# A change to a kernel

A Trainium2 kernel in raw Bass. Each change is traced through the code before it is run; then its result is given, and at the end why.

## The inputs

From the reference program:

~~~python
kernel_name = 'mk_xattn_ffn_d1_seqx_r8_05dd63'
~~~

The reference program's inputs, by name, type and shape:

~~~text
x: float32 [4, 256, 128]
ctx_1024: float32 [4, 256, 128]
mask_BxS2_bf1: bool [4, 256]
L0_xattn_g_x: float32 [128]
L0_xattn_b_x: float32 [128]
L0_xattn_g_l: float32 [128]
L0_xattn_b_l: float32 [128]
L0_xattn_Wq: float32 [128, 1024]
L0_xattn_Wkv: float32 [128, 2048]
L0_xattn_Wout: float32 [1024, 128]
L0_xattn_g_o: float32 [128]
L0_xattn_b_o: float32 [128]
L0_ffn_centroids: float32 [64, 128]
L0_ffn_expert_biases: float32 [64]
L0_ffn_Ws_up: float32 [128, 64]
L0_ffn_Ws_down: float32 [64, 128]
L0_ffn_W_up: float32 [64, 128, 64]
L0_ffn_W_down: float32 [64, 64, 128]
~~~

## The kernel

This version passes the check below. Parts that the changes do not touch are left out, as marked.

~~~python
import math
from contextlib import ExitStack
import concourse.bass as bass
from concourse import mybir
F32 = mybir.dt.float32
F32R = mybir.dt.float32r
F16 = mybir.dt.float16
U8 = mybir.dt.uint8
I32 = mybir.dt.int32
ALU = mybir.AluOpType
ACT = mybir.ActivationFunctionType
AX_X = mybir.AxisListType.X
P = 128
# ... lines 14 to 17 left out
LEAST = -3.0e38
RANGE16 = 4096.0
LN_RANGE16 = math.log(RANGE16)
def xattn_moe(nc, x, ctx_in, mask, g_x, b_x, g_l, b_l, wq, wkv, wout, g_o, b_o,
              centroids, expert_biases, ws_up, ws_down, w_up, w_down, out):
    B, S, D = x.shape
    T = B * S
    NT = T // P
    KEYS = 2 * S
    KT = KEYS // P
    QT = S // P
    DH = 64
    INNER = wq.shape[1]
    PAIRS = INNER // (2 * DH)
    SCALE = DH ** -0.5
    E, _, FF = w_up.shape
    FT = E * FF // P
    TILES = 2 * QT
# ... lines 36 to 38 left out
    with stack:
        def sem(name):
            return stack.enter_context(nc.semaphore(name))
        def lay(offset, specs):
            made = []
            for name, shape, dt in specs:
                size = 4 if dt in (F32, F32R) else 2 if dt == F16 else 1
                for n in shape[1:]:
                    size *= n
                made.append(nc.alloc_sbuf_tensor_at(name, shape, dt, offset=offset))
                offset += (size + 31) // 32 * 32
            return made, offset
        base = (nc.sbuf_base + 31) // 32 * 32
        (ident, one16, ident16, zeros16, cols, stats, mv, rs, shift, tmp, pick16, ones, range_v, neg_max, p_bias, ln_range, p_sum, p_rinv,
         ), top = lay(base, [
# ... lines 54 to 56 left out
            ("pick16", [P, E], F16), ("ones", [P, P], F32), ("range_v", [P, 8], F32),
            ("neg_max", [P, TILES], F32), ("p_bias", [P, TILES], F32), ("ln_range", [P, 1], F32), ("p_sum", [P, 2, TILES], F32),
# ... lines 59 to 67 stand in the diff
            ("p16", [P, TILES, 2, KEYS], F16),
# ... lines 69 to 79 stand in the diff
        (squares,), _ = lay(v_base, [("squares", [P, INNER], F32)])
        print("slack", nc.sbuf_top - 2 * E * FF * 4 - raw_base)
        assert raw_base <= nc.sbuf_top - 2 * E * FF * 4
        raw_base = (nc.sbuf_top - 2 * E * FF * 4) // 32 * 32
        (wq_s, wkv_s, wv_hi, wv_lo, mask_u8), end1 = lay(raw_base, [
            ("wq_s", [P, INNER], F32), ("wkv_s", [P, 2 * INNER], F32),
            ("wv_hi", [P, INNER], F32R), ("wv_lo", [P, INNER], F32R),
            ("mask_u8", [P, B, S], U8),
        ])
# ... lines 89 to 101 left out
        (outT,), _ = lay(h_base, [("outT", [P, T], F32)])
# ... lines 103 to 107 left out
        LAST = FT - LEAD
# ... lines 109 to 117 left out
        (sel16, h_hi, h_lo, cwT16, wd_hi, wd_lo, wu_hi, wu_lo, wsu_hi, wsu_lo, xf_hi, xf_lo), end3 = lay(step_base, [
# ... lines 119 to 121 left out
            ("wsu_hi", [P, FF], F32R), ("wsu_lo", [P, FF], F32R),
            ("xf_hi", [P, T], F32R), ("xf_lo", [P, T], F32R),
# ... lines 124 to 144 stand in the diff
        spread_at = {3 * n: CLOSING + 2 + n for n in range(FT - 3 - CLOSING)}
        spread_at[3 * len(spread_at) + 2] = FT - 1
        closing = []
        for n, item in enumerate(halves):
# ... lines 149 to 152 left out
        for what, tile, half in closing:
# ... lines 154 to 163 left out
        s_wq, s_wk, s_wv, s_wo = sem("s_wq"), sem("s_wk"), sem("s_wv"), sem("s_wo")
        s_late = sem("s_late")
# ... lines 166 to 168 left out
        s_pool = sem("s_pool")
        s_dve = sem("s_dve")
        s_table = sem("s_table")
# ... lines 172 to 181 stand in the diff
        s_held = sem("s_held")
        s_score, s_masked, s_exp = sem("s_score"), sem("s_masked"), sem("s_exp")
# ... lines 184 to 186 left out
        s_av, s_rb, s_rbsb, s_ao, s_wout, s_woscaled = (sem("s_av"), sem("s_rb"), sem("s_rbsb"), sem("s_ao"), sem("s_wout"),
                                                       sem("s_woscaled"))
        s_q, s_qhi, s_qlo = sem("s_q"), sem("s_qhi"), sem("s_qlo")
        s_outT, s_outTt, s_d2 = sem("s_outT"), sem("s_outTt"), sem("s_d2")
# ... lines 191 to 206 left out
        def row(v):
            return v.rearrange("(a d) -> a d", a=1)
# ... lines 209 to 213 left out
        def _(sp):
# ... lines 215 to 223 left out
            for i, v in enumerate((g_x, b_x, g_l, b_l)):
                sp.dma_start(cols[:, i:i + 1], col(v)).then_inc(s_cols, 16)
            sp.dma_start(wo_s[:, :, :], wout.rearrange("(r p) d -> p r d", p=P)).then_inc(s_wo, 16)
            sp.dma_start(mask_u8[:, :, :],
                         mask.rearrange("(o b) s -> o b s", o=1).broadcast_to([P, B, S])).then_inc(s_mask, 16)
            def load_experts(part):
# ... lines 230 to 232 left out
                sp.dma_start(wdn_s[:, bass.ds(part * (FT // PAIRS), FT // PAIRS), :],
                             w_down[bass.ds(part * (E // PAIRS), E // PAIRS), :, :]
                             .rearrange("(t two) f d -> (two f) t d", two=2)).then_inc(s_wdn, 16)
            def turn_p(i, t):
# ... lines 237 to 260 stand in the diff
                             y_out[:, 4 * half:4 * half + 4, :]).then_inc(s_out, 16)
            sp.wait_ge(s_out, 32)
        LATE = 16 * 7
        @block.gpsimd
        def _(pool):
            pool.memset(ident[:, :], 0.0).then_inc(s_pool, 1)
# ... lines 267 to 273 stand in the diff
            pool.wait_ge(s_pool, 3)
            for m, fill in ((ident, 1.0), (one16, 1.0), (ident16, 1.0 / RANGE16)):
                pool.affine_select(out=m[:, :], in_=m[:, :], compare_op=ALU.not_equal, fill=fill,
                                   base=0, pattern=[[-1, P]], channel_multiplier=1).then_inc(s_pool, 1)
            pool.wait_ge(s_pick, 1)
            for part in range(2):
                pool.affine_select(out=pick16[:, :], in_=pick16[:, :], compare_op=ALU.not_equal,
                                   fill=1.0 / RANGE16, base=-part * E, pattern=[[-1, E]],
                                   channel_multiplier=1).then_inc(s_pick, 1)
                pool.wait_ge(s_pick, part + 2)
# ... lines 284 to 289 stand in the diff
                    .then_inc(s_kvlo, 1)
            pool.wait_ge(s_wo, 16)
            pool.wait_ge(s_range, 3)
            pool.tensor_scalar(wo_s[:, :, :], wo_s[:, :, :], range_v[:, 7:8], None, ALU.mult).then_inc(s_woscaled, 1)
            def split(i, t):
                pool.wait_ge(s_exp, i * TILES + t + 1)
# ... lines 296 to 299 left out
                pool.tensor_tensor(p16[:, t, 1, :], prob[:, t, :], p16[:, t, 0, :], ALU.subtract).then_inc(s_plo, 1)
            for i in range(STEPS):
                for t in range(DMA_TILES):
                    split(i, t)
# ... lines 304 to 310 stand in the diff
            pool.tensor_tensor(wsu_lo[:, :], wsu[:, :], wsu_hi[:, :].bitcast(F32), ALU.subtract).then_inc(s_sw, 1)
            pool.tensor_tensor(wsd_lo[:, :], wsd[:, :], wsd_hi[:, :].bitcast(F32), ALU.subtract).then_inc(s_sw, 1)
# ... lines 313 to 328 left out
            pool.wait_ge(s_wup, 16 * PAIRS)
            pool.wait_ge(s_wdn, 16 * PAIRS)
# ... lines 331 to 347 left out
            for f in range(LAST, FT):
                pool.tensor_copy(last_wd_hi[:, f - LAST, :], wdn_s[:, f, :]).then_inc(s_pchain, 1)
                pool.wait_ge(s_pchain, FT + f + 1)
                pool.tensor_tensor(last_wd_lo[:, f - LAST, :], wdn_s[:, f, :],
# ... lines 352 to 376 stand in the diff
                for q in range(QT):
                    j = b // 2 * NT + 4 + b % 2 * QT + q
# ... lines 379 to 389 stand in the diff
                    act.activation(kvT[:, b, part * S:(part + 1) * S],
# ... lines 391 to 407 stand in the diff
            act.wait_ge(s_squares, 1)
            act.activation(squares[:, 0:4], cols[:, :], ACT.Square, accum_out=range_v[:, 1:2]).then_inc(s_squares, 1)
# ... lines 410 to 418 stand in the diff
                    act.wait_ge(s_plo, (i - 1) * DMA_TILES + t + 1)
                elif i:
# ... lines 421 to 425 left out
            def shift_range(i, t):
                act.wait_ge(s_masked, i * TILES + t + 2)
                if i:
                    act.wait_ge(s_exp, (i - 1) * TILES + t + 2)
                act.activation(p_bias[:, t:t + 2], neg_max[:, t:t + 2], ACT.Identity, bias=ln_range[:, 0:1])\
                    .then_inc(s_bias, 1)
            def last_high(i):
# ... lines 433 to 445 stand in the diff
                        act.wait_ge(s_range, 3)
# ... lines 447 to 474 stand in the diff
                shift_range(i, 2)
                exp(i, 2)
# ... lines 477 to 483 stand in the diff
            def fill_selector(half):
                cut = slice(half * E // 2, (half + 1) * E // 2)
                act.activation(sel16[:, cut, :], pick16[:, cut].unsqueeze(2).broadcast_to([P, E // 2, FF]),
                               ACT.Copy).then_inc(s_sel, 1)
# ... lines 488 to 493 left out
            def xf_high(half):
                act.wait_ge(s_xfT, half + 1)
                act.activation(xf_hi[:, half * 512:(half + 1) * 512], xfT[:, half * 512:(half + 1) * 512],
                               ACT.Copy).then_inc(s_xfhi, 1)
# ... lines 498 to 515 left out
            def shared_high():
                act.wait_ge(s_ssilu, 1)
                act.activation(h_hi[0:FF, 1, :], hs[:, :], ACT.Copy).then_inc(s_shi, 1)
# ... lines 519 to 522 left out
            def h_high(f, u, guard=True):
# ... lines 524 to 526 left out
                act.activation(h_hi[:, u, :], h_all[:, bass.ds(f * T, T)], ACT.Copy).then_inc(s_hhi, 1)
# ... lines 528 to 547 left out
            for f in range(LAST, FT):
# ... lines 549 to 551 left out
                act.activation(last_hi[:, f - LAST, :], h[:, f, :], ACT.Copy).then_inc(s_hhi, 1)
# ... lines 553 to 555 left out
            act.activation(yT[:, 512:1024], ps[:, Y_BANK + 1, :], ACT.Copy).then_inc(s_yT[1], 1)
        @block.tensor
        def _(pe):
            def three(o, a_hi, a_lo, b_hi, b_lo, start=True, stop=True):
                skip = not (start and stop)
# ... lines 561 to 574 stand in the diff
                if b >= 2:
                    pe.wait_ge(s_kvT, 2 * (b - 1))
                for j in range(KT):
# ... lines 578 to 608 stand in the diff
            pe.wait_ge(s_range, 2)
            for what, n in OPENING:
                if what == "v":
                    b, j, half = n // (2 * KT), n // 2 % KT, n % 2
                    if n % (2 * KT) == 0:
                        pe.wait_ge(s_kvlo, b + 1)
                    if v_before(n) is not None:
                        pe.wait_ge(s_vlo, v_before(n) + 1)
                    cut = slice(half * 512, (half + 1) * 512)
                    three(ps[:, v_bank(n), :], kv_hi[:, b, j * P:(j + 1) * P],
# ... lines 619 to 639 stand in the diff
                if i:
                    pe.wait_ge(s_ao, i)
                terms = [(j, v, p) for v, p in ((0, 0), (0, 1), (1, 0)) for j in range(KT)]
                for n, (j, v, p) in enumerate(terms):
                    for head in range(2):
                        cut = slice(head * DH, (head + 1) * DH)
                        mm = pe.matmul(ps[cut, AV_BANK, 0:S],
                                       v16[:, b * KT + j, v, pair * P + head * DH:pair * P + (head + 1) * DH],
                                       pT[:, i % 2, head, p * KT + j, :, :].rearrange("p q c -> p (q c)"),
                                       start=(n == 0), stop=(n == len(terms) - 1), skip_group_check=True)
# ... lines 650 to 662 stand in the diff
            def turn_last(i):
                pe.wait_ge(s_exp, (i + 1) * TILES)
                if i:
                    pe.wait_ge(s_lastTlo, i)
                for j in range(KT):
                    mm = pe.transpose(ps[:, TURN_BANK, j * P:(j + 1) * P], prob[:, LAST_TILE, j * P:(j + 1) * P],
                                      ident[:, :])
# ... lines 670 to 678 stand in the diff
                    at = (4 * half + j) * P
                    mm = pe.transpose(ps[:, bank, j * P:(j + 1) * P], outT[:, at:at + P], ident[:, :])
# ... lines 681 to 715 stand in the diff
            turn_out(1, TURN_BANK)
            def turn_input(half):
                pe.wait_ge(s_xh, half + 1)
                for j in range(4):
                    mm = pe.transpose(ps[:, 4 + half, j * P:(j + 1) * P], xh[:, 4 * half + j, :], ident[:, :])
                mm.then_inc(s_xhT, 1)
            def affinities(half):
# ... lines 723 to 725 left out
                for j in range(4):
                    at = (4 * half + j) * P
                    mm = pe.matmul(ps[:, 6 + half, j * E:(j + 1) * E], xfT[:, at:at + P], centT[:, :],
                                   start=True, stop=True)
                mm.then_inc(s_aff, 1)
            def shared_up(half):
                cut = slice(half * 512, (half + 1) * 512)
                return three(ps[0:FF, Y_BANK + half, :], wsu_hi[:, :], wsu_lo[:, :],
                             xf_hi[:, cut], xf_lo[:, cut])
            def up_half(u, half, hi=wu_hi, lo=wu_lo):
                cut = slice(half * 512, (half + 1) * 512)
# ... lines 737 to 756 left out
            def spread(f, guard=True):
# ... lines 758 to 760 left out
                for half in range(2):
                    mm = pe.matmul(ps[:, CW_BANK + half, :], w, cwT16[:, half * 512:(half + 1) * 512],
                                   start=True, stop=True)
                mm.then_inc(s_cwb, 1)
            def down_half(half, w_hi, w_lo, h_hi, h_lo):
                return three(ps[:, Y_BANK + half, :], w_hi, w_lo, h_hi, h_lo, start=False, stop=False)
            def down(f, u):
                pe.wait_ge(s_hlo, f + 1)
                pe.wait_ge(s_wd, f + 1)
                for half in range(2):
                    cut = slice(half * 512, (half + 1) * 512)
                    mm = down_half(half, wd_hi[:, u, :], wd_lo[:, u, :], h_hi[:, u, cut], h_lo[:, u, cut])
                mm.then_inc(s_down, 1)
            for f in range(2, LEAD):
                if f == LEAD - 2:
# ... lines 776 to 781 left out
                    mm.then_inc(s_cwt, 1)
# ... lines 783 to 808 left out
            for what, f, half in closing:
# ... lines 810 to 812 left out
                elif what == "up":
# ... lines 814 to 817 left out
                    if half == 1:
                        mm.then_inc(s_u, 1)
                else:
# ... lines 821 to 829 left out
                    if f < LAST and half == 1:
                        mm.then_inc(s_down, 1)
                    if f == FT - 1:
                        mm.then_inc(s_last, 1)
            for g in range(2):
# ... lines 835 to 838 left out
                mm.then_inc(s_yt, 1)
        @block.vector
        def _(dve):
# ... lines 842 to 873 left out
            def spread_of(half):
                at = half * NT
# ... lines 876 to 882 left out
            def normalise_half(half):
                at = half * NT
# ... lines 885 to 895 left out
            def split_tokens(b):
                dve.wait_ge(s_kvT, 2 * (b + 1))
                dve.tensor_copy(kv_hi[:, b, :], kvT[:, b, :]).then_inc(s_kvhi, 1)
                if b >= B // 2:
                    return
# ... lines 901 to 912 stand in the diff
                dve.tensor_copy(range_v[:, 2:4], ps[:, OUT_BANK, 0:2]).then_inc(s_range, 1)
# ... lines 914 to 931 left out
            token_moments(1)
# ... lines 933 to 939 stand in the diff
                dve.wait_ge(s_score, i * TILES + t + 1)
# ... lines 941 to 948 stand in the diff
                if i >= 2:
                    dve.wait_ge(s_rb, i - 1)
                dve.reciprocal(p_rinv[:, i % 2, :], p_sum[:, i % 2, :]).then_inc(s_rinv, 1)
            def take_inverse(i):
# ... lines 953 to 976 stand in the diff
                    dve.wait_ge(s_vhi, n + 1)
                    here = (slice(None), n // 2, slice(n % 2 * 512, (n % 2 + 1) * 512))
# ... lines 979 to 990 stand in the diff
                        dve.tensor_scalar(mask_add[:, :, 0:S], mask_u8[:, :, :], -MASKED, MASKED, ALU.mult, ALU.add)\
# ... lines 992 to 999 stand in the diff
                    dve.wait_ge(s_outTt, half + 1)
                    moments(turned[half], 4 * n)
# ... lines 1002 to 1005 left out
            def centre_and_gain(half):
                n = 2 * half
                dve.wait_ge(s_late, LATE)
# ... lines 1009 to 1028 left out
            for i in range(1, STEPS):
                if i >= 3:
# ... lines 1031 to 1042 stand in the diff
            take_inverse(STEPS - 2)
            invert(STEPS - 1)
            last_low(STEPS - 1)
# ... lines 1046 to 1054 left out
            dve.tensor_copy(centT[:, :], ps[:, AV_BANK, 0:E]).then_inc(s_centT, 1)
# ... lines 1056 to 1062 left out
            def take(half):
                rows = slice(4 * half, 4 * half + 4)
                if half == 1:
                    cut = slice(half * 512, (half + 1) * 512)
# ... lines 1067 to 1163 left out
~~~

## The check

Each version is built for the chip and then run in the instruction-level simulator with its race detector on. The run must end, and the outputs must be finite and agree with the reference within bounds. A version can fail by a data race, a semaphore race, a deadlock, NaN or inf, wrong values, a read of memory that it has not written, or a refusal by the build. The simulator fills memory that was never written with NaN and refuses most reads of bytes that still belong to an earlier tile.

## Change 1, to the kernel above

~~~diff
--- before.py
+++ after.py
@@ -59,9 +59,8 @@
             ("p_rinv", [P, 2, TILES], F32),
         ])
         step_base = top
-        (tok, x_in, kvT, wqT, wkT), end1 = lay(step_base, [
+        (tok, x_in, kvT), end1 = lay(step_base, [
             ("tok", [P, B, KT, P], F32), ("x_in", [P, NT, P], F32), ("kvT", [P, B, KEYS], F32),
-            ("wqT", [P, PAIRS, P], F32), ("wkT", [P, PAIRS, 2, P], F32),
         ])
         (sc, prob, p16, pT, rinv_sb, ao), end2 = lay(step_base, [
             ("sc", [P, TILES, KEYS], F32), ("prob", [P, TILES, KEYS], F32),
@@ -69,11 +68,13 @@
             ("pT", [P, 2, 2, 2 * KT, QT, P], F16), ("rinv_sb", [P, S], F32), ("ao", [P, S], F32),
         ])
         v_base = max(end1, end2)
-        (v16, w_all, kv_hi, kv_lo, q_hi, q_lo, mask_add, wo_s), raw_base = lay(v_base, [
+        (v16, wq_hi, wq_lo, wk_hi, wk_lo, kv_hi, kv_lo, k_hi, k_lo, q_hi, q_lo, mask_add, wo_s), raw_base = lay(v_base, [
             ("v16", [P, B * KT, 2, INNER], F16),
-            ("w_all", [P, PAIRS, 4, P], F32R),
+            ("wq_hi", [P, INNER], F32R), ("wq_lo", [P, INNER], F32R),
+            ("wk_hi", [P, INNER], F32R), ("wk_lo", [P, INNER], F32R),
             ("kv_hi", [P, B, KEYS], F32R), ("kv_lo", [P, B, KEYS], F32R),
-            ("q_hi", [P, 2, T], F32R), ("q_lo", [P, 2, T], F32R),
+            ("k_hi", [P, 2, KEYS], F32R), ("k_lo", [P, 2, KEYS], F32R),
+            ("q_hi", [P, 2, 2 * S], F32R), ("q_lo", [P, 2, 2 * S], F32R),
             ("mask_add", [P, B, KEYS], F32), ("wo_s", [P, PAIRS, P], F32),
         ])
         v_end = v_base + B * KT * INNER * 4
@@ -124,21 +125,32 @@
         ])
         assert end3 <= v_base
         ps = stack.enter_context(nc.psum_tensor("ps", [P, 8, 512], F32))
-        OUT_BANK, SCORE_BANK, TURN_BANK, AV_BANK, Q_BANK = 0, 2, 5, 6, 7
+        OUT_BANK, K_BANK, SCORE_BANK, TURN_BANK, AV_BANK, Q_BANK = 0, 1, 2, 5, 6, 7
         SCORE_BANKS = 3
         DMA_TILES = TILES - 1
         LAST_TILE = TILES - 1
         STEPS = PAIRS * B
         U_BANK, CW_BANK, Y_BANK = 2, 6, 0
+        def step(i):
+            return i // (STEPS // 2), i % (STEPS // 2) // 2, 2 * (i // (STEPS // 2)) + i % 2
+        turns = [(what, i, t) for i in range(STEPS + 2)
+                 for what, t in [("score", t) for t in range(TILES) if i < STEPS] + [("spread", 0)]
+                 if what == "score" or i >= 2]
+        turns = [(what, i - 2 if what == "spread" else i, t) for what, i, t in turns]
+        def turn_bank(*what):
+            return SCORE_BANK + turns.index(what) % SCORE_BANKS
+        def turn_before(*what):
+            n = turns.index(what) - SCORE_BANKS
+            return turns[n] if n >= 0 else None
         def v_bank(n):
-            return (0, 1)[n % 2] if n < 8 else (0, 1, 6, 7)[n % 4]
+            return (0, 5, 3, 4)[n % 4] if n < 16 else (0, 5, 6)[n % 3]
         def v_before(n):
             return max((m for m in range(n) if v_bank(m) == v_bank(n)), default=None)
         CHUNKS = 2 * B * KT
-        between = {1: ["t2"], 2: ["m1"], 3: ["t3", "m2"], 5: ["m3"], 7: ["q0"], 8: ["q1"], 9: ["q2"], 10: ["q3"], 13: ["s0"], 14: ["s1"],
-                   16: ["s2", "b0"], 17: ["x0", "x1"], 18: ["s3", "b2"], 20: ["x2"], 22: ["x3"]}
+        between = {1: ["t2"], 3: ["t3"], 9: ["k0"], 10: ["q0"], 12: ["k1"], 14: ["s0"], 15: ["b0"], 16: ["x0", "x1"], 17: ["s1"],
+                   18: ["b2"], 20: ["x2"], 22: ["x3"]}
         OPENING = [item for n in range(CHUNKS) for item in [f"v{n}"] + between.get(n, [])]
-        OPENING = [(item.rstrip("0123456789"), int(item.lstrip("vtmqsxb"))) for item in OPENING]
+        OPENING = [(item.rstrip("0123456789"), int(item.lstrip("vtkqsxb"))) for item in OPENING]
         CLOSING = LAST - 10
         halves = [(what, tile, half) for f in range(CLOSING, FT) for what, tile in (("up", f + LEAD), ("down", f))
                   for half in range(2) if tile < FT]
@@ -172,10 +184,10 @@
         s_var, s_std = sem("s_var"), sem("s_std")
         s_tok, s_tokc = sem("s_tok"), sem("s_tokc")
         s_shift, s_shift2 = sem("s_shift"), sem("s_shift2")
-        s_tp, s_kvtp = sem("s_tp"), sem("s_kvtp")
-        s_wT = sem("s_wT")
+        s_kvtp = sem("s_kvtp")
         s_kvT, s_kvhi, s_kvlo = sem("s_kvT"), sem("s_kvhi"), sem("s_kvlo")
-        s_m, s_mhi, s_mlo = sem("s_m"), sem("s_mhi"), sem("s_mlo")
+        s_wqhi, s_wqlo, s_wkhi, s_wklo = sem("s_wqhi"), sem("s_wqlo"), sem("s_wkhi"), sem("s_wklo")
+        s_k, s_khi, s_klo = sem("s_k"), sem("s_khi"), sem("s_klo")
         s_wvhi, s_wvlo = sem("s_wvhi"), sem("s_wvlo")
         s_v, s_vhi, s_vlo = sem("s_v"), sem("s_vhi"), sem("s_vlo")
         s_maskadd = sem("s_maskadd")
@@ -237,24 +249,27 @@
                 sp.wait_ge(s_plo, i * DMA_TILES + t + 1)
                 if t == 0 and i >= 2:
                     sp.wait_ge(s_av, i - 1)
-                sp.dma_start_transpose(pT[:, i % 2, t // QT, :, t % QT, :],
+                sp.dma_start_transpose(pT[:, i % 2, t % 2, :, t // 2, :],
                                        p16[:, t, :, :].rearrange("p a k -> p (a k)")).then_inc(s_turned[t], 16)
+            def load_late():
+                sp.wait_ge(s_av, STEPS // 2)
+                sp.dma_start(x_res[:, :, :], x.rearrange("b (q p) d -> p (b q) d", p=P)).then_inc(s_late, 16)
+                sp.dma_start(go_row[:, :], row(g_o).broadcast_to([P, P])).then_inc(s_late, 16)
+                sp.dma_start(bo_row[:, :], row(b_o).broadcast_to([P, P])).then_inc(s_late, 16)
+                sp.dma_start(bias_row[:, :], row(expert_biases).broadcast_to([P, E])).then_inc(s_late, 16)
+                sp.dma_start(cent[:, :], centroids).then_inc(s_late, 16)
+                sp.dma_start(wsu[:, :], ws_up).then_inc(s_late, 16)
+                sp.dma_start(wsd[:, :], ws_down).then_inc(s_late, 16)
             for i in range(STEPS):
                 for t in range(DMA_TILES):
                     turn_p(i, t)
+                if i == STEPS // 2 + 4:
+                    load_late()
                 if i % B == 2:
                     if i == 2:
                         sp.wait_ge(s_maskadd, 1)
                         sp.wait_ge(s_vlo, CHUNKS)
                     load_experts(i // B)
-            sp.wait_ge(s_av, STEPS - 2)
-            sp.dma_start(x_res[:, :, :], x.rearrange("b (q p) d -> p (b q) d", p=P)).then_inc(s_late, 16)
-            sp.dma_start(go_row[:, :], row(g_o).broadcast_to([P, P])).then_inc(s_late, 16)
-            sp.dma_start(bo_row[:, :], row(b_o).broadcast_to([P, P])).then_inc(s_late, 16)
-            sp.dma_start(bias_row[:, :], row(expert_biases).broadcast_to([P, E])).then_inc(s_late, 16)
-            sp.dma_start(cent[:, :], centroids).then_inc(s_late, 16)
-            sp.dma_start(wsu[:, :], ws_up).then_inc(s_late, 16)
-            sp.dma_start(wsd[:, :], ws_down).then_inc(s_late, 16)
             for half in range(2):
                 sp.wait_ge(s_y, half + 1)
                 sp.dma_start(out.rearrange("b (q p) d -> p (b q) d", p=P)[:, 4 * half:4 * half + 4, :],
@@ -267,7 +282,6 @@
             pool.memset(one16[:, :], 0.0).then_inc(s_pool, 1)
             pool.memset(ident16[:, :], 0.0).then_inc(s_pool, 1)
             pool.memset(zeros16[:, :], 0.0).then_inc(s_pool, 1)
-            pool.memset(wkT[:, :, :, :], 0.0).then_inc(s_pool, 1)
             pool.memset(pick16[:, :], 0.0).then_inc(s_pick, 1)
             pool.memset(ones[:, :], 1.0).then_inc(s_pool, 1)
             pool.memset(ln_range[:, :], LN_RANGE16).then_inc(s_pool, 1)
@@ -284,6 +298,10 @@
             pool.wait_ge(s_wvhi, 1)
             pool.tensor_tensor(wv_lo[:, :], wkv_s[:, INNER:2 * INNER], wv_hi[:, :].bitcast(F32),
                                ALU.subtract).then_inc(s_wvlo, 1)
+            pool.wait_ge(s_wkhi, 1)
+            pool.tensor_tensor(wk_lo[:, :], wkv_s[:, 0:INNER], wk_hi[:, :].bitcast(F32), ALU.subtract).then_inc(s_wklo, 1)
+            pool.wait_ge(s_wqhi, 1)
+            pool.tensor_tensor(wq_lo[:, :], wq_s[:, :], wq_hi[:, :].bitcast(F32), ALU.subtract).then_inc(s_wqlo, 1)
             for b in range(B // 2, B):
                 pool.wait_ge(s_kvhi, b + 1)
                 pool.tensor_tensor(kv_lo[:, b, :], kvT[:, b, :], kv_hi[:, b, :].bitcast(F32), ALU.subtract)\
@@ -304,7 +322,7 @@
             pool.wait_ge(s_late, LATE)
             pool.tensor_tensor(x_res[:, :, :], x_res[:, :, :],
                                bo_row[:, :].unsqueeze(1).broadcast_to([P, NT, P]), ALU.add).then_inc(s_xres, 1)
-            pool.wait_ge(s_wout, PAIRS * B + 1)
+            pool.wait_ge(s_wout, STEPS)
             pool.tensor_copy(wsu_hi[:, :], wsu[:, :]).then_inc(s_sw, 1)
             pool.tensor_copy(wsd_hi[:, :], wsd[:, :]).then_inc(s_sw, 1)
             pool.wait_ge(s_sw, 2)
@@ -352,25 +370,13 @@
                                    last_wd_hi[:, f - LAST, :].bitcast(F32), ALU.subtract).then_inc(s_wd, 1)
         @block.scalar
         def _(act):
+            act.dma_start(wkv_s[:, INNER:2 * INNER], wkv[:, INNER:2 * INNER]).then_inc(s_wv, 16)
             act.dma_start(wkv_s[:, 0:INNER], wkv[:, 0:INNER]).then_inc(s_wk, 16)
             act.dma_start(wq_s[:, :], wq).then_inc(s_wq, 16)
-            act.dma_start(wkv_s[:, INNER:2 * INNER], wkv[:, INNER:2 * INNER]).then_inc(s_wv, 16)
             def root(half):
                 act.wait_ge(s_var, half + 1)
                 act.activation(rs[:, half * NT:(half + 1) * NT], tmp[:, 0, half * NT:(half + 1) * NT], ACT.Sqrt)\
                     .then_inc(s_std, 1)
-            def evac_wk(g):
-                act.wait_ge(s_tp, g + 1)
-                for head in range(2):
-                    cut = slice(head * DH, (head + 1) * DH)
-                    act.activation(wkT[cut, 4 * g:4 * g + 4, head, :],
-                                   ps[cut, SCORE_BANK + g, :].rearrange("p (r c) -> p r c", r=4),
-                                   ACT.Copy).then_inc(s_wT, 1)
-            def evac_wq(g):
-                act.wait_ge(s_tp, g + 3)
-                act.activation(wqT[:, 4 * g:4 * g + 4, :],
-                               ps[:, SCORE_BANK + 2 + g, :].rearrange("p (r c) -> p r c", r=4),
-                               ACT.Copy).then_inc(s_wT, 1)
             def normalise_context(b):
                 if b % 2 == 0:
                     act.wait_ge(s_shift, b // 2 + 1)
@@ -379,11 +385,6 @@
                     ins = act.activation(tok[:, b, q, :], tok[:, b, q, :], ACT.Identity,
                                          bias=shift[:, j:j + 1], scale=rs[:, j:j + 1])
                     ins.then_inc(s_tokc, 1)
-            def m_high(g):
-                act.wait_ge(s_m, g + 1)
-                act.activation(w_all[:, 2 * g:2 * g + 2, 0:2, :],
-                               ps[:, SCORE_BANK + g, :].rearrange("p (r k c) -> p r k c", r=2, k=2),
-                               ACT.Copy).then_inc(s_mhi, 1)
             def evac_tokens(b):
                 act.wait_ge(s_kvtp, b + 1)
                 for part in range(2):
@@ -391,17 +392,15 @@
                                    ps[:, AV_BANK + b % 2, part * S:(part + 1) * S], ACT.Identity,
                                    bias=cols[:, 2 * part + 1:2 * part + 2],
                                    scale=cols[:, 2 * part:2 * part + 1]).then_inc(s_kvT, 1)
-            act.wait_ge(s_pool, 10)
+            act.wait_ge(s_pool, 9)
             act.activation(tmp[:, 1, 0:1], ident[:, 0:1], ACT.Sqrt).then_inc(s_table, 1)
-            evac_wk(0)
-            evac_wk(1)
-            root(0)
-            evac_wq(0)
-            evac_wq(1)
             act.wait_ge(s_wv, 16)
             act.activation(wv_hi[:, :], wkv_s[:, INNER:2 * INNER], ACT.Copy).then_inc(s_wvhi, 1)
             act.activation(squares[:, :], wkv_s[:, INNER:2 * INNER], ACT.Square,
                            accum_out=range_v[:, 0:1]).then_inc(s_squares, 1)
+            root(0)
+            act.wait_ge(s_wk, 16)
+            act.activation(wk_hi[:, :], wkv_s[:, 0:INNER], ACT.Copy).then_inc(s_wkhi, 1)
             normalise_context(0)
             normalise_context(1)
             act.wait_ge(s_cols, 64)
@@ -410,9 +409,10 @@
             evac_tokens(0)
             root(1)
             evac_tokens(1)
-            m_high(0)
             normalise_context(2)
             normalise_context(3)
+            act.wait_ge(s_wq, 16)
+            act.activation(wq_hi[:, :], wq_s[:, :], ACT.Copy).then_inc(s_wqhi, 1)
             def exp(i, t):
                 act.wait_ge(s_bias, i * 2 + t // 2 + 1)
                 if i and t < DMA_TILES:
@@ -433,13 +433,14 @@
                 act.wait_ge(s_lastT, i + 1)
                 if i >= 2:
                     act.wait_ge(s_av, i - 1)
-                act.activation(pT[:, i % 2, LAST_TILE // QT, 0:KT, LAST_TILE % QT, :],
+                act.activation(pT[:, i % 2, LAST_TILE % 2, 0:KT, LAST_TILE // 2, :],
                                ps[:, TURN_BANK, :].rearrange("p (j c) -> p j c", j=KT), ACT.Copy).then_inc(s_lastThi, 1)
-            def q_high(c, quarter, bank=Q_BANK):
-                act.wait_ge(s_q, c + 1)
-                head, half = quarter % 2, quarter // 2
-                act.activation(q_hi[:, head, half * 512:(half + 1) * 512], ps[:, bank, :],
-                               ACT.Copy).then_inc(s_qhi, 1)
+            def k_high(i):
+                act.wait_ge(s_k, i + 1)
+                act.activation(k_hi[:, i % 2, :], ps[:, K_BANK, :], ACT.Copy).then_inc(s_khi, 1)
+            def q_high(j):
+                act.wait_ge(s_q, j + 1)
+                act.activation(q_hi[:, j % 2, :], ps[:, Q_BANK, :], ACT.Copy).then_inc(s_qhi, 1)
             for what, n in OPENING:
                 if what == "v":
                     if n == 0:
@@ -447,28 +448,32 @@
                     act.wait_ge(s_v, n + 1)
                     act.activation(v16[:, n // 2, 0, n % 2 * 512:(n % 2 + 1) * 512], ps[:, v_bank(n), :], ACT.Copy,
                                    scale=range_v[:, 6:7]).then_inc(s_vhi, 1)
-                elif what == "m":
-                    m_high(n)
                 elif what == "t":
                     evac_tokens(n)
+                elif what == "k":
+                    k_high(n)
                 elif what == "q":
-                    q_high(n, n, SCORE_BANK + 2 + n % 2)
+                    q_high(n)
                 elif what == "b":
                     shift_range(0, n)
                 elif what == "x":
                     exp(0, n)
             def evac_out(half):
-                act.wait_ge(s_wout, PAIRS * B - 1 + 2 * half)
-                act.activation(outT[:, half * 512:(half + 1) * 512], ps[:, OUT_BANK + half, :], ACT.Copy)\
+                act.wait_ge(s_wout, STEPS // 2 * (half + 1))
+                act.activation(outT[:, half * 512:(half + 1) * 512], ps[:, OUT_BANK, :], ACT.Copy)\
                     .then_inc(s_outT, 1)
             def root2(n, last):
                 act.wait_ge(s_var2, last + 1)
                 cut = slice(4 * n, 4 * last + 4)
                 act.activation(rs[:, cut], tmp[:, 0, cut], ACT.Sqrt).then_inc(s_std2, 1)
             for i in range(1, STEPS):
+                if i == STEPS // 2 + 3:
+                    evac_out(0)
+                if i + 1 < STEPS:
+                    k_high(i + 1)
+                    if i % 2 == 1:
+                        q_high((i + 1) // 2)
                 shift_range(i, 0)
-                if 2 <= i <= STEPS - B + 1:
-                    q_high(i + 2, (i - 2) % B)
                 exp(i, 0)
                 exp(i, 1)
                 last_high(i - 1)
@@ -477,7 +482,6 @@
                 exp(i, 3)
             last_high(STEPS - 1)
             act.activation(cols[:, 0:1], ident[:, 0:1], ACT.Sqrt).then_inc(s_table, 1)
-            evac_out(0)
             root2(0, 0)
             evac_out(1)
             root2(1, 2)
@@ -561,14 +565,7 @@
                 pe.matmul(o, a_hi, b_hi, start=start, stop=False, skip_group_check=skip)
                 pe.matmul(o, a_hi, b_lo, start=False, stop=False, skip_group_check=skip)
                 return pe.matmul(o, a_lo, b_hi, start=False, stop=stop, skip_group_check=skip)
-            pe.wait_ge(s_pool, 10)
-            for g, (w, loaded) in enumerate(((wkv_s, s_wk), (wkv_s, s_wk), (wq_s, s_wq), (wq_s, s_wq))):
-                pe.wait_ge(loaded, 16)
-                for j in range(4):
-                    r = 4 * (g % 2) + j
-                    mm = pe.transpose(ps[:, SCORE_BANK + g, j * P:(j + 1) * P], w[:, r * P:(r + 1) * P],
-                                      ident[:, :])
-                mm.then_inc(s_tp, 1)
+            pe.wait_ge(s_pool, 9)
             def transpose_tokens(b):
                 pe.wait_ge(s_tok, b + 1)
                 pe.wait_ge(s_tokc, QT * (b + 1))
@@ -578,31 +575,47 @@
                     mm = pe.transpose(ps[:, AV_BANK + b % 2, j * P:(j + 1) * P], tok[:, b, j, :],
                                       ident[:, :])
                 mm.then_inc(s_kvtp, 1)
-            pe.wait_ge(s_wT, 6)
-            def head_matrices(g):
-                for j in range(2):
-                    r = 2 * g + j
-                    mm = pe.matmul(ps[:, SCORE_BANK + g, j * 256:(j + 1) * 256], wqT[:, r, :],
-                                   wkT[:, r, :, :], start=True, stop=True)
-                mm.then_inc(s_m, 1)
-            head_matrices(0)
             transpose_tokens(0)
             transpose_tokens(1)
-            head_matrices(1)
-            head_matrices(2)
-            head_matrices(3)
-            def queries(pair, quarter, bank=Q_BANK):
-                head, half = quarter % 2, quarter // 2
-                rows = slice(2 * half, 2 * half + 2)
-                three(ps[:, bank, :].rearrange("p (b s) -> p b s", b=2),
-                      w_all[:, pair, head, :], w_all[:, pair, 2 + head, :],
-                      kv_hi[:, rows, S:2 * S], kv_lo[:, rows, S:2 * S]).then_inc(s_q, 1)
-            def scores(i, t):
-                b = i % B
-                head, qt = t // QT, t % QT
-                at = b * S + qt * P
-                three(ps[:, SCORE_BANK + (i * TILES + t) % SCORE_BANKS, :], q_hi[:, head, at:at + P], q_lo[:, head, at:at + P],
-                      kv_hi[:, b, :], kv_lo[:, b, :]).then_inc(s_score, 1)
+            def keys(i):
+                half, pair, b = step(i)
+                cut = slice(pair * P, (pair + 1) * P)
+                if i == 0:
+                    pe.wait_ge(s_wklo, 1)
+                    pe.wait_ge(s_kvlo, 2)
+                if i == STEPS // 2:
+                    pe.wait_ge(s_kvlo, B)
+                if i:
+                    pe.wait_ge(s_klo, i)
+                three(ps[:, K_BANK, :], wk_hi[:, cut], wk_lo[:, cut], kv_hi[:, b, :], kv_lo[:, b, :]).then_inc(s_k, 1)
+            def queries(j):
+                half, pair, b = step(2 * j)
+                cut = slice(pair * P, (pair + 1) * P)
+                if j == 0:
+                    pe.wait_ge(s_wqlo, 1)
+                else:
+                    pe.wait_ge(s_qlo, j)
+                three(ps[:, Q_BANK, :].rearrange("p (b s) -> p b s", b=2), wq_hi[:, cut], wq_lo[:, cut],
+                      kv_hi[:, b:b + 2, S:2 * S], kv_lo[:, b:b + 2, S:2 * S]).then_inc(s_q, 1)
+            def scores(i, qt):
+                at = i % 2 * S + qt * P
+                for head in range(2):
+                    follow(turn_before("score", i, 2 * qt + head))
+                for n, (a, c) in enumerate(((q_hi, k_hi), (q_hi, k_lo), (q_lo, k_hi))):
+                    for head in range(2):
+                        rows = slice(head * DH, (head + 1) * DH)
+                        mm = pe.matmul(ps[:, turn_bank("score", i, 2 * qt + head), :], a[rows, i // 2 % 2, at:at + P],
+                                       c[rows, i % 2, :], start=(n == 0), stop=(n == 2), skip_group_check=True)
+                        if n == 2:
+                            mm.then_inc(s_score, 1)
+            def follow(earlier):
+                if earlier is None:
+                    return
+                what, i, t = earlier
+                if what == "score":
+                    pe.wait_ge(s_masked, i * TILES + t + 1)
+                else:
+                    pe.wait_ge(s_rbsb, i + 1)
             pe.wait_ge(s_squares, 2)
             pe.matmul(ps[:, OUT_BANK, 0:2], ones[:, :], range_v[:, 0:2], start=True, stop=True).then_inc(s_range, 1)
             pe.wait_ge(s_wvlo, 1)
@@ -619,21 +632,20 @@
                           kv_lo[:, b, j * P:(j + 1) * P], wv_hi[:, cut], wv_lo[:, cut]).then_inc(s_v, 1)
                 elif what == "t":
                     transpose_tokens(n)
+                elif what == "k":
+                    keys(n)
                 elif what == "q":
-                    if n == 0:
-                        pe.wait_ge(s_kvlo, B)
-                        pe.wait_ge(s_mlo, PAIRS // 2)
-                    if n >= 2:
-                        pe.wait_ge(s_qlo, n - 1)
-                    queries(0, n, SCORE_BANK + 2 + n % 2)
+                    queries(n)
                 elif what == "s":
                     if n == 0:
-                        pe.wait_ge(s_qlo, 4)
-                    if n >= SCORE_BANKS:
-                        pe.wait_ge(s_masked, n + 1 - SCORE_BANKS)
+                        pe.wait_ge(s_klo, 1)
+                        pe.wait_ge(s_qlo, 1)
+                        pe.wait_ge(s_vlo, 13)
+                    else:
+                        pe.wait_ge(s_vlo, 16)
                     scores(0, n)
             def attend(i):
-                pair, b = i // B, i % B
+                half, pair, b = step(i)
                 for t in range(DMA_TILES):
                     pe.wait_ge(s_turned[t], 16 * (i + 1))
                 pe.wait_ge(s_lastTlo, i + 1)
@@ -650,13 +662,11 @@
                 mm.then_inc(s_av, 1)
             def spread_inverse(i):
                 pe.wait_ge(s_rinv, i + 1)
-                pe.wait_ge(s_qlo, min(i + 5, STEPS))
-                if i:
-                    pe.wait_ge(s_rbsb, i)
+                follow(turn_before("spread", i, 0))
                 for qt in range(QT):
                     for head in range(2):
-                        t = head * QT + qt
-                        mm = pe.matmul(ps[head * DH:(head + 1) * DH, Q_BANK, qt * P:(qt + 1) * P],
+                        t = qt * 2 + head
+                        mm = pe.matmul(ps[head * DH:(head + 1) * DH, turn_bank("spread", i, 0), qt * P:(qt + 1) * P],
                                        p_rinv[:, i % 2, t:t + 1].broadcast_to([P, DH]), ident[:, :],
                                        start=True, stop=True)
                 mm.then_inc(s_rb, 1)
@@ -670,9 +680,15 @@
                 mm.then_inc(s_lastT, 1)
             def project(i):
                 pe.wait_ge(s_ao, i + 1)
-                pair, at = i // B, i % B * S
-                pe.matmul(ps[:, OUT_BANK + at // 512, at % 512:at % 512 + S], wo_s[:, pair, :], ao[:, :],
+                half, pair, b = step(i)
+                if i == STEPS // 2:
+                    pe.wait_ge(s_outT, 1)
+                    clear_out()
+                at = i % 2 * S
+                pe.matmul(ps[:, OUT_BANK, at:at + S], wo_s[:, pair, :], ao[:, :],
                           start=False, stop=False, skip_group_check=True).then_inc(s_wout, 1)
+            def clear_out():
+                pe.matmul(ps[:, OUT_BANK, :], zeros16[:, 0:P], zeros16[:, :], start=True, stop=True)
             def turn_out(half, bank):
                 pe.wait_ge(s_outT, half + 1)
                 for j in range(4):
@@ -681,35 +697,28 @@
                 mm.then_inc(s_outTt, 1)
             pe.wait_ge(s_vlo, CHUNKS)
             pe.wait_ge(s_woscaled, 1)
-            for n in range(2):
-                mm = pe.matmul(ps[:, OUT_BANK + n, :], zeros16[:, 0:P], zeros16[:, :], start=True, stop=True)
-            mm.then_inc(s_wout, 1)
-            def score_step(i, t):
-                if t == 0 and i % B == 0:
-                    pe.wait_ge(s_qlo, i + 2)
-                if t == 0 and i % B == 2:
-                    pe.wait_ge(s_qlo, i + 2)
-                pe.wait_ge(s_masked, i * TILES + t + 1 - SCORE_BANKS)
-                scores(i, t)
+            clear_out()
+            keys(2)
+            queries(1)
             for i in range(1, STEPS + 2):
                 if i < STEPS:
-                    for t in range(TILES):
-                        score_step(i, t)
+                    pe.wait_ge(s_klo, i + 1)
+                    pe.wait_ge(s_qlo, i // 2 + 1)
+                    scores(i, 0)
+                    scores(i, 1)
                 if i <= STEPS:
                     turn_last(i - 1)
                 if i >= 2:
+                    attend(i - 2)
                     spread_inverse(i - 2)
-                    attend(i - 2)
                 if i >= 3:
                     project(i - 3)
-                if i <= STEPS - B:
-                    if i == 1:
-                        pe.wait_ge(s_qlo, B)
-                    else:
-                        pe.wait_ge(s_rbsb, i - 1)
-                    queries((i + 3) // B, (i - 1) % B)
+                if i + 2 < STEPS:
+                    keys(i + 2)
+                    if i % 2 == 0:
+                        queries(i // 2 + 1)
                 if i == STEPS + 1:
-                    turn_out(0, SCORE_BANK + 1)
+                    turn_out(0, K_BANK)
             project(STEPS - 1)
             pe.wait_ge(s_late, LATE)
             pe.transpose(ps[:, AV_BANK, 0:E], cent[:, :], ident[0:E, 0:E]).then_inc(s_cent, 1)
@@ -901,12 +910,6 @@
                 dve.wait_ge(s_kvhi, b + 1)
                 dve.tensor_tensor(kv_lo[:, b, :], kvT[:, b, :], kv_hi[:, b, :].bitcast(F32), ALU.subtract)\
                    .then_inc(s_kvlo, 1)
-            def m_low(g):
-                dve.wait_ge(s_mhi, g + 1)
-                dve.tensor_tensor(w_all[:, 2 * g:2 * g + 2, 2:4, :],
-                                  ps[:, SCORE_BANK + g, :].rearrange("p (r k c) -> p r k c", r=2, k=2),
-                                  w_all[:, 2 * g:2 * g + 2, 0:2, :].bitcast(F32), ALU.subtract)\
-                   .then_inc(s_mlo, 1)
             def value_range():
                 bits = range_v[:, :].bitcast(I32)
                 dve.wait_ge(s_range, 1)
@@ -933,7 +936,6 @@
             spread_of(1)
             split_tokens(0)
             normalise_half(1)
-            m_low(0)
             split_tokens(1)
             value_range()
             def mask_scores(i, t):
@@ -941,8 +943,8 @@
                 if i:
                     dve.wait_ge(s_exp, (i - 1) * TILES + t + 1)
                 dve.sem_inc(s_held, 1)
-                return dve.tensor_tensor_reduce(sc[:, t, :], ps[:, SCORE_BANK + (i * TILES + t) % SCORE_BANKS, :],
-                                                mask_add[:, i % B, :], -SCALE, -LEAST, ALU.add, ALU.min,
+                return dve.tensor_tensor_reduce(sc[:, t, :], ps[:, turn_bank("score", i, t), :],
+                                                mask_add[:, step(i)[2], :], -SCALE, -LEAST, ALU.add, ALU.min,
                                                 neg_max[:, t:t + 1]).then_inc(s_masked, 1)
             def invert(i):
                 dve.wait_ge(s_exp, (i + 1) * TILES)
@@ -953,24 +955,27 @@
                 dve.wait_ge(s_rb, i + 1)
                 if i:
                     dve.wait_ge(s_ao, i)
-                dve.tensor_copy(rinv_sb[:, :], ps[:, Q_BANK, 0:S]).then_inc(s_rbsb, 1)
+                dve.tensor_copy(rinv_sb[:, :], ps[:, turn_bank("spread", i, 0), 0:S]).then_inc(s_rbsb, 1)
             def normalise_out(i):
                 dve.wait_ge(s_av, i + 1)
                 dve.wait_ge(s_rbsb, i + 1)
-                dve.wait_ge(s_wout, i + 1)
+                if i:
+                    dve.wait_ge(s_wout, i)
                 dve.tensor_tensor(ao[:, :], ps[:, AV_BANK, 0:S], rinv_sb[:, :], ALU.mult).then_inc(s_ao, 1)
             def last_low(i):
                 dve.wait_ge(s_lastThi, i + 1)
-                dve.tensor_tensor(pT[:, i % 2, LAST_TILE // QT, KT:2 * KT, LAST_TILE % QT, :],
+                dve.tensor_tensor(pT[:, i % 2, LAST_TILE % 2, KT:2 * KT, LAST_TILE // 2, :],
                                   ps[:, TURN_BANK, :].rearrange("p (j c) -> p j c", j=KT),
-                                  pT[:, i % 2, LAST_TILE // QT, 0:KT, LAST_TILE % QT, :], ALU.subtract)\
+                                  pT[:, i % 2, LAST_TILE % 2, 0:KT, LAST_TILE // 2, :], ALU.subtract)\
                    .then_inc(s_lastTlo, 1)
-            def q_low(c, quarter, bank=Q_BANK):
-                dve.wait_ge(s_qhi, c + 1)
-                head, half = quarter % 2, quarter // 2
-                cut = slice(half * 512, (half + 1) * 512)
-                dve.tensor_tensor(q_lo[:, head, cut], ps[:, bank, :], q_hi[:, head, cut].bitcast(F32),
-                                  ALU.subtract).then_inc(s_qlo, 1)
+            def k_low(i):
+                dve.wait_ge(s_khi, i + 1)
+                dve.tensor_tensor(k_lo[:, i % 2, :], ps[:, K_BANK, :], k_hi[:, i % 2, :].bitcast(F32), ALU.subtract)\
+                   .then_inc(s_klo, 1)
+            def q_low(j):
+                dve.wait_ge(s_qhi, j + 1)
+                dve.tensor_tensor(q_lo[:, j % 2, :], ps[:, Q_BANK, :], q_hi[:, j % 2, :].bitcast(F32), ALU.subtract)\
+                   .then_inc(s_qlo, 1)
             dve.wait_ge(s_range, 3)
             for what, n in OPENING:
                 if what == "v":
@@ -979,12 +984,12 @@
                     dve.scalar_tensor_tensor(out=v16[:, here[1], 1, here[2]], in0=ps[:, v_bank(n), :],
                                              scalar=range_v[:, 6:7], in1=v16[:, here[1], 0, here[2]],
                                              op0=ALU.mult, op1=ALU.subtract).then_inc(s_vlo, 1)
-                elif what == "m":
-                    m_low(n)
                 elif what == "t":
                     split_tokens(n)
+                elif what == "k":
+                    k_low(n)
                 elif what == "q":
-                    q_low(n, n, SCORE_BANK + 2 + n % 2)
+                    q_low(n)
                 elif what == "s":
                     if n == 0:
                         dve.wait_ge(s_mask, 16)
@@ -992,8 +997,9 @@
                            .then_inc(s_maskadd, 1)
                         dve.wait_ge(s_maskadd, 1)
                         chained()
-                    mask_scores(0, n)
-            turned = [[ps[:, bank, j * P:(j + 1) * P] for j in range(4)] for bank in (SCORE_BANK + 1, TURN_BANK)]
+                    mask_scores(0, 2 * n)
+                    mask_scores(0, 2 * n + 1)
+            turned = [[ps[:, bank, j * P:(j + 1) * P] for j in range(4)] for bank in (K_BANK, TURN_BANK)]
             def variances(n):
                 half = n // 2
                 if n % 2 == 0:
@@ -1031,12 +1037,14 @@
                     normalise_out(i - 3)
                 mask_scores(i, 0)
                 mask_scores(i, 1)
-                if 2 <= i <= STEPS - B + 1:
-                    q_low(i + 2, (i - 2) % B)
+                if i + 1 < STEPS:
+                    k_low(i + 1)
                 mask_scores(i, 2)
                 mask_scores(i, 3)
                 if i >= 2:
                     take_inverse(i - 2)
+                if i + 1 < STEPS and i % 2 == 1:
+                    q_low((i + 1) // 2)
                 invert(i - 1)
                 last_low(i - 1)
             normalise_out(STEPS - 3)
~~~

### Trace

1. Hunks in order, with STEPS = 32, TILES = 4, S = 256, KEYS = 512.
   - Layout: drops `wqT`, `wkT` and `w_all`; adds `wq_hi/lo`, `wk_hi/lo` and `k_hi/lo`; halves `q_hi/lo`.
   - Banks: `K_BANK = 1`. New `step`, `turns`, `turn_bank`, `turn_before`, `v_bank` and `between`.
   - Semaphores: `s_tp`, `s_wT`, `s_m*` leave; `s_wq*`, `s_wk*`, `s_k*` enter.
   - SP: `pT` index order (head = t % 2), and `load_late` at i = 20.
   - Pool: one memset fewer, `wk_lo` and `wq_lo` added, `s_wout` wait of STEPS.
   - ACT: new load order, `wk_hi`, `wq_hi`, `k_high`, `q_high(j)`, `evac_out(0)` at i = 19.
   - PE: `keys`, `queries(j)`, paired-head `scores`, `follow`, spreads in rotating banks, one OUT bank cleared twice.
   - DVE: `k_low`, `q_low(j)`, two masks per opening `s` item, `normalise_out` waits `s_wout` i.

2. Space. `w_all` took 16384 B, and the four w halves take 4 × 4096 = 16384. `k_hi/lo` add 8192, `q_hi/lo` give back 8192, so the net is 0. Old end1 was at step_base + 8192 + 4096 + 8192 + 4096 + 8192 = 32768. The end2 group has at least 8192 + 8192 + 8192 + 16384, which is above that, so `v_base` does not move and the assert keeps its value.

3. `s_pool`. The memsets ident, one16, ident16, zeros16, ones, ln_range make 6, and three `affine_select` make 9. This agrees with `wait_ge(s_pool, 9)` on ACT and PE.

4. New weight halves. ACT writes `wk_hi` after `s_wk` 16, pool writes `wk_lo` after `s_wkhi`, and `keys(0)` waits `s_wklo`. `wq_hi` is written after `normalise_context(3)`, then `wq_lo`, and `queries(0)` waits `s_wqlo`. Pool reaches `kv_lo` of b = 2 after `s_wqhi`, which ACT raises before OPENING, so v16 (which waits `s_kvlo` 3) has no cycle here.

5. Bank 7, shared by the transpose of tokens 3 and `queries(0)`. Does q0 overwrite unread tokens? q0 follows v10, whose `v_before` is 6, so PE has waited `s_vlo` 7. DVE runs `split_tokens(3)`, which waits `s_kvT` 8, before its v4 work, so the tokens have been read by then. Bank 6 first goes to v17, after v16 waited `s_vlo` 14, by which time tokens 2 are read too.

6. `k_hi` slots. `keys(i+2)` is issued after `scores(i)`. Slot i % 2 is rewritten only after `s_k` reaches i + 3. The Trainium skill's TensorE page says matmuls complete in program order, so the reads of `scores(i)` are over. `K_BANK` reuse: `keys(i)` waits `s_klo` i, which `k_low(i-1)` gives. For `keys(3)` at PE i = 1, `k_low(2)` sits after `mask_scores(1,1)`, which needs only `scores(1,0)`. Queries: j = 1 is issued before the loop, j = 2 at i = 2, j = 15 at i = 28; ACT and DVE take them at i = 1, 3, 29, matching.

7. Paired-head operands. Rows 0:64 and 64:128 start at legal partitions on both operands, the output is `[P, 512]` fp32, one bank. Two row tiles of one tiling mode may not write one bank and quadrant at once; consecutive turns give different banks mod 3, and a reused bank goes through `follow`.

8. OPENING by hand: v0 v1 t2 v2 v3 t3 v4 … v9 k0 v10 q0 v11 v12 k1 v13 v14 s0 v15 b0 v16 x0 x1 v17 s1. Score turns at i = 0 are indices 0 to 3, hence banks 2, 3, 4, 2. `v_bank` for n < 16 is `(0, 5, 3, 4)[n % 4]`: v12 in 0, v13 in 5, v14 in 3, v15 in 4.

9. Can s0 write a bank whose value chunk is still unread? PE issues v14 into bank 3 after waiting `s_vlo` 11. Next is s0: `wait_ge(s_klo, 1)`, `wait_ge(s_qlo, 1)`, `wait_ge(s_vlo, 13)`. Then `scores(0, 0)` writes tile 0 in bank 2 and tile 1 in bank 3. `turn_before("score", 0, 1)` is index -2, so `follow(None)` returns without a wait.

10. What proves v14 was read? ACT reads bank 3 after `s_v` 15 and raises `s_vhi` to 15; DVE reads it again and raises `s_vlo` to 15. A wait at 13 covers chunks 0 to 12 only. `s_qlo` 1 belongs after v10 and `s_klo` 1 after v9 in DVE's order, both earlier than v14. So nothing orders the start=True matmul of head 1 in bank 3 after the ACT and DVE reads of v14. PE order covers v14's own write, not its readers. The next item confirms the needed count: s1 uses banks 4 and 2, and its `s_vlo` 16 does cover v15 in bank 4.

11. Timing there: in PE's queue only one matmul of s0 stands between v14 and the second matmul of s0, while ACT must still copy and DVE must then read. DVE's read could well see score data. The missing order holds on every schedule.

12. Remaining places. Spread 0 is index 12, bank 2, preceded by ("score", 2, 1); score (3, 2), index 15, waits `s_rbsb` 1, given by `take_inverse(0)` at DVE i = 2. `evac_out(0)` at ACT i = 19 waits `s_wout` 16, from `project(15)` at PE i = 18; `project(16)` at i = 19 waits `s_outT` 1. No cycle appears. `clear_out` at half time follows that wait. Where `outT` and the late loads lie relative to live buffers is decided by left-out lines.

13. Could p16 overlay unread `kvT`? `p16` starts at step_base + 16384, which is `kvT` b = 2, and b = 3 lies under tile 1. The printed writer of the low half is pool, which also made `kv_lo`; the writer of the high half is left out.

14. Forecast: no build refusal or cycle shows in the printed lines, and the first fault met is bank 3 between v14's readers on ACT and DVE and `scores(0, 0)` on PE. It is an unordered access pair, which the race detector should report before values are compared.

Verdict before the run: it fails with a data race (chance of passing: 4 in 100).

### Result

The version failed with a data race.

~~~text
PsumBankConflict: PSUM bank conflict (core 0): Activation READ(ps) and the earlier PE WRITE(ps) both use PSUM bank 3, partitions 0-31, and nothing orders them: the earlier instruction is PE instruction #77 and engine Activation is only synchronized with PE instructions through #71.
Prior Instruction I-2215 :  PE Matmult out=[dt.float32@ps_set+1536:[[4096, 128], [1, 512]]] in=[dt.float32r@k_hi_83_set+65536:[[1024, 64], [1, 512]], dt.float32r@q_lo_86_set+65536:[[1024, 64], [1, 128]]] start_tensor_calc=False stop_tensor_calc=True tile_size=(64, 128) tile_position=(64, 0)  update:S[s_score]++1
Current Instruction I-1150 : ACT Activation wait:S[s_v]>=15 out=[dt.float16@v16_76_set+14336:[[32768, 128], [1, 512]]] in=[dt.float32@ps_set+1536:[[4096, 128], [1, 512]], 0, dt.float32@range_v_61_set+6:[[8, 128], [1, 1]], 0] func=ActivationFunctionType.Copy  update:S[s_vhi]++1
~~~

## Trying a fix

Steps 9 and 10 found this fault. PE #77, the last head-1 matmul of s0, writes bank 3; I-1150 is v14's ACT copy behind `s_v` 15, synchronized only through #71. The wait needs `s_vlo` 15, covering both readers of v14.

~~~diff
--- before.py
+++ after.py
@@ -641,5 +641,5 @@
                         pe.wait_ge(s_klo, 1)
                         pe.wait_ge(s_qlo, 1)
-                        pe.wait_ge(s_vlo, 13)
+                        pe.wait_ge(s_vlo, 15)
                     else:
                         pe.wait_ge(s_vlo, 16)
~~~

DVE raises `s_vlo` to 15 after v14's `s_vhi` 15, so both reads of bank 3 precede s0. PE has already issued v14 and DVE handles it before masking s0, so no cycle arises. Bank 2 has no value chunk, and s1 already waits for v15. No count or space changes. The remaining risk is a hidden fault in left-out lines, chiefly the early `outT` write and late loads. Chance of passing: 85 in 100.

The patched version passed the check.

The run confirms that a wait for 15 on `s_vlo` ends the reported race and that no second fault stops the check; the patched version was not run on a chip. The patch cures the fault with the lowest `s_vlo` count that covers v14's readers, but the wait stands before all of `s0`, so it also holds head 0's matmuls into bank 2, which do not need it. It gives up a possible overlap: the first matmuls of `s0` can no longer start before DVE has read v14. The wait of 16 in `s1` needed no mending.

## Why change 1 failed

A PSUM bank and quadrant may pass from its readers to a new writer on another engine only when the write is ordered after every read, here by a wait that counts the last read or one that implies it. PE's queue order covers v14's own write, not its readers. The printed code and the message show the missing order, and the Trainium skill's PSUM page requires two engines to be kept apart per bank and quadrant. Before the change, value chunks used banks 0, 1, 6 and 7 and scores 2 to 4, so this handover never arose. On a chip the results could be wrong: that page reports wrong reads on a collision, and a late reader would get scores instead of values.

The trace in hindsight. The forecast before the first run was right, with the right cause. Steps 8 to 10 decided it. One slip: step 6 says that `mask_scores(1,1)` "needs only `scores(1,0)`"; it also waits for `s_exp` 2, from `exp(0, 1)`, which needs no later PE item, so the conclusion stands. The passing run of the patched version supports steps 2 to 7 and 12 for the checker. Step 13 and the late-load layout in step 12 rested on left-out lines; that run shows no fault there.

To carry over. When a PSUM bank rotation for one kind of work hands banks over to another rotation, find the last user of each bank in issue order and check that the waits before the new writer, directly or through another ordering, place it after all of that user's readers.
